# A change to a kernel

A Trainium2 kernel in raw Bass for eight cores. Each change is traced through the code before it is run; then its result is given, and at the end why.

## The inputs

From the reference program:

~~~python
kernel_name = 'mk_cond_seq_d4_seqx_r4_36b2bd'
~~~

The reference program's inputs, by name, type and shape, before any split over the cores:

~~~text
x: float32 [64, 64, 256]
cond_256: float32 [64, 64]
L0_cond_norm_w: float32 [256, 64]
L0_cond_up_w: float32 [2048, 256]
L0_cond_down_w: float32 [256, 1024]
L1_cond_attn_gamma_w: float32 [256, 64]
L1_cond_attn_beta_w: float32 [256, 64]
L1_cond_W_q: float32 [256, 256]
L1_cond_W_k: float32 [256, 256]
L1_cond_W_v: float32 [256, 256]
L1_cond_W_o: float32 [256, 256]
L1_cond_attn_alpha_w: float32 [256, 64]
L1_cond_ffn_gamma_w: float32 [256, 64]
L1_cond_ffn_beta_w: float32 [256, 64]
L1_cond_gate_w: float32 [1024, 256]
L1_cond_hidden_w: float32 [1024, 256]
L1_cond_out_w: float32 [256, 1024]
L1_cond_out_b: float32 [256]
L1_cond_ffn_alpha_w: float32 [256, 64]
L2_cond_weight: float32 [256]
L2_cond_bias: float32 [256]
L2_cond_lin_w: float32 [256, 64]
L2_cond_lin_b: float32 [256]
L3_cond_Wd: float32 [128, 256]
L3_cond_bd: float32 [128]
L3_cond_Wu: float32 [256, 128]
L3_cond_bu: float32 [256]
L3_cond_Wdd: float32 [32768, 64]
L3_cond_bdd: float32 [32768]
L3_cond_Wdu: float32 [32768, 64]
L3_cond_bdu: float32 [32768]
~~~

## The kernel

This version passes the check below. Parts that the changes do not touch are left out, as marked.

~~~python
from contextlib import ExitStack
import numpy as np
import concourse.bass as bass
from concourse import mybir
F32 = mybir.dt.float32
F32R = mybir.dt.float32r
BF16 = mybir.dt.bfloat16
I32 = mybir.dt.int32
ALU = mybir.AluOpType
ACT = mybir.ActivationFunctionType
P = 128
CORES = 8
BATCH, L, D = 64, 64, 256
# ... lines 14 to 17 left out
NB = BATCH // CORES
TOK = NB * L
DC = D // P
FC = FF // P
TILES = TOK // P
BLOCKS = 2
BT = TOK // BLOCKS
BS = NB // BLOCKS
QUARTERS = 4
QW = FF // QUARTERS
# ... lines 28 to 31 left out
PAIRS = NB // 2
MAGIC = 1.5 * 2.0 ** 23
SCORE_SCALE = (HEAD / D) ** 0.5
N_FA, N_BIAS, N_AA = range(3)
NAT = 3 * NB
# ... lines 37 to 39 left out
WARM_UP = (15, 3)
UP_01, UP_23, DOWN = range(3)
HYPER_PIECE = [3 + k for k in range(CHUNKS)]
def wait(eng, sem, value):
    if value > 0:
        eng.wait_ge(sem, value)
def three_pass(tensor, out, stationary, moving, start, stop):
    (s_hi, s_lo), (m_hi, m_lo) = stationary, moving
# ... lines 48 to 54 stand in the diff
    adapter = nc.dram_tensor("adapter_weights", (2 * NB, HYPER), F32, kind="Internal").ap()
    nat_dram = nc.dram_tensor("natural_rows", (NAT, D), F32, kind="Internal").ap()
    out_tiles = out.rearrange("(i p) d -> p i d", p=P)
    with ExitStack() as whole:
        def sem(name):
            return whole.enter_context(nc.semaphore(name))
        def sbuf(name, shape, dtype=F32, stack=whole):
            return stack.enter_context(nc.sbuf_tensor(name, shape, dtype))
        def bank(name):
            return whole.enter_context(nc.psum_tensor(name, [P, 512], F32))
        def shared(pad, *alternatives):
# ... lines 66 to 69 left out
            def room(shape, dtype):
                return -(-int(np.prod(shape[1:])) * (2 if dtype == BF16 else 4) // 32) * 32
            sbuf(pad, [P, max(sum(room(*t[1:]) for t in tensors) for tensors in alternatives) // 4])
            return made
        X = sbuf("X", [P, TILES, D])
        xn = sbuf("xn", [P, TILES, D])
# ... lines 76 to 82 left out
        CT = sbuf("CT", [P, 8, DC, NB])
# ... lines 84 to 86 left out
        sumsq = sbuf("sumsq", [P, TILES])
        rstd = sbuf("rstd", [P, TILES])
        mean_sq = sbuf("mean_sq", [P, TILES])
        minus_half = sbuf("minus_half", [P, 3])
        stats = sbuf("stats", [P, TILES, 6])
        moments = sbuf("moments", [P, TILES, 2])
# ... lines 93 to 99 left out
        v_bd = sbuf("v_bd", [P, NB, 2, HEAD, 8])
# ... lines 101 to 103 left out
        (ring,), (wd, wu) = shared(
            "ring_pad", [("ring", [P, SLOTS, PIECE], F32)], [("wd", [P, NB, D], F32), ("wu", [P, NB, D], F32)])
        (wa_hi, wa_lo), (km1, q1, o0, o1, hy_more, nat, nat_a), (base_in,) = shared(
            "up_pad",
            [(n, [P, QUARTERS, DC, 2 * QW], F32R) for n in ("wa_hi", "wa_lo")],
            [("km1", [P, 2, DC * BS, L], F32), ("q1", [P, DC * BS, 2, L], F32)]
            + [(n, [P, DC, BT], F32) for n in ("o0", "o1")] + [("hy_more", [P, 2, 2, 512], F32), ("nat", [P, TILES, 2, D], F32), ("nat_a", [P, TILES, D], F32)],
            [("base_in", [P, 4, D], F32)])
        (ones, ident_bf, absmax, q_step, q_inv, y_scale, part_max, abs_sum, w_scale, w_rec,
          gelu, quant, q_t, wd_q, _, condw_in, _, prod_01, a_hi, a_lo), (_, wc_raw), (wc_hi, wc_lo) = shared(
            "ffn_pad",
            [("ones", [P, P], F32), ("ident_bf", [P, P], BF16),
             *((n, [P, 8], F32) for n in ("absmax", "q_step", "q_inv", "y_scale")),
             ("part_max", [P, TILES, QUARTERS], F32), *((n, [P, 8], F32) for n in ("abs_sum", "w_scale", "w_rec")),
             ("gelu", [P, 3, QW], F32), ("quant", [P, 2, FF], BF16), ("q_t", [P, 2, FC, P], BF16), ("wd_q", [P, FC, D], BF16),
             ("after_weights", [P, 4 * D + 1016], F32),
             ("condw_in", [C, 7 * D], F32), ("after_condw", [P, D], F32), ("prod_01", [P, 2, FF], F32),
             ("a_hi", [P, TILES, DC, P], F32R), ("a_lo", [P, TILES, DC, P], F32R)],
            [("no_raw", [P, 3, PIECE], F32), ("wc_raw", [P, 3, PIECE], F32)],
            [("wc_hi", [P, 3, PIECE], F32R), ("wc_lo", [P, 3, PIECE], F32R)])
        (first, x_t1), (km0, prod_23), (act_hi, act_lo) = shared(
            "km_pad", [("first", [P, NB + P + DC * P], F32), ("x_t1", [P, DC, P], F32)],
            [("km0", [P, 2, DC * BS, L], F32), ("prod_23", [P, 2, FF], F32)],
            [(n, [P, FC, BT], F32R) for n in ("act_hi", "act_lo")])
        (q0, prob, prob_t), (silu, act_f, x_t, x_b, result, down) = shared(
# ... lines 129 to 133 left out
            + [("result", [P, TILES, D], F32), ("down", [P, 2, BT], F32)])
        km, q_half, attended = [km0, km1], [q0, q1], [o0, o1]
        prod = [prod_01[:, 0], prod_01[:, 1], prod_23[:, 0], prod_23[:, 1]]
        x_t_in = [first[:, NB + P:].rearrange("p (c t) -> p c t", c=DC), x_t1[:, :, :],
# ... lines 138 to 150 left out
        a_u = [bank_u0, bank_u1, bank_o]
# ... lines 152 to 159 left out
        ct_ps = bank_s[:, :].rearrange("p (w c j b) -> p w j c b", w=2, c=DC, j=4)[:, :, :, :, 0:NB]
        ct0_ps = [bank_p[:, 0:NB], bank_t[:, 0:NB]]
# ... lines 162 to 164 left out
        condw_ld, small_ld, base_ld, wb_ld = (
            sem(n) for n in ("condw_ld", "small_ld", "base_ld", "wb_ld"))
        x_ld = [sem(f"x_ld{g}") for g in range(BLOCKS)]
        first_ld, xt1_ld, xt_ld, up0_ld = sem("first_ld"), sem("xt1_ld"), sem("xt_ld"), sem("up0_ld")
        up_ld = [sem(f"up_ld{q}") for q in range(QUARTERS)]
        ffn_ld = [sem(f"ffn_ld{i}") for i in range(3)]
        ring_ld = [sem(f"ring_ld{s}") for s in range(SLOTS)]
        warm_zero, ident_made, ones_made, bd_ones_made, v_zero = (
# ... lines 173 to 179 stand in the diff
        sq_first, sq_made, sq_last = (sem(n) for n in ("sq_first", "sq_made", "sq_last"))
        half_made, mean_sq_made, rstd_made = sem("half_made"), sem("mean_sq_made"), sem("rstd_made")
        a_h_made, a_hi_made, a_lo_dve, a_lo_pool = (
# ... lines 183 to 189 stand in the diff
        n_xn_made, n_turned, n_hg_made, n_h_made, n_hi_made, n_lo_made = (
            sem("n_" + n) for n in ("xn_made", "turned", "hg_made", "h_made", "hi_made", "lo_made"))
        k_done, q_done, v_done, km_made, q_made, v_made = (
            sem("b_" + n) for n in ("k_done", "q_done", "v_done", "km_made", "q_made", "v_made"))
        score_done, max_done, shift_done, exp_done, p_turned, pt_made, pv_done = (
            sem("b_" + n) for n in ("score_done", "max_done", "shift_done", "exp_done", "p_turned", "pt_made", "pv_done"))
        recip_done, on_made, proj_done = sem("b_recip_done"), sem("b_on_made"), sem("b_proj_done")
        b_yt_made, b_resid_done = sem("b_yt_made"), sem("b_resid_done")
        c_up_done, silu_done, c_prod_done, act_hi_made, act_lo_made, c_y_done = (
            sem("c_" + n) for n in ("up_done", "silu_done", "prod_done", "act_hi_made", "act_lo_made", "y_done"))
        act_lo_last = sem("c_act_lo_last")
        lin_made = sem("nat_lin_made")
        cols_made, nat_turned, nat_rows_made, nat_st, nat_ld = (
            sem("nat_" + n) for n in ("cols_made", "turned", "rows_made", "st", "ld"))
        nat_a_ld, base_made = sem("nat_a_ld"), sem("base_made")
        c_bias_made, c_scaled, c_resid_done = sem("c_bias_made"), sem("c_scaled"), sem("c_resid_done")
        wd_ld, wu_ld = ([sem(f"{w}_ld{g}") for g in range(BLOCKS)] for w in ("wd", "wu"))
        c_used = sem("c_used")
        wd_made, wu_made, stats_done = sem("wd_made"), sem("wu_made"), sem("stats_done")
        d_xn_made, d_turned, d_xt_made, d_xb_made, d_down_done, d_relu_done, d_out_done, d_res_made, stored = (
            sem("d_" + n) for n in ("xn_made", "turned", "xt_made", "xb_made", "down_done", "relu_done", "out_done", "res_made",
# ... lines 211 to 215 left out
        def up_index(t, q):
            return 2 * QUARTERS * (t // 2) + 2 * q + t % 2
        def up_half(tensor, q, c):
            return tensor[:, q, c]
        def up_in(q, c):
            return slot_of(q // 2)[:, (q % 2) * 1024 + c * 512:(q % 2) * 1024 + (c + 1) * 512]
# ... lines 222 to 227 left out
        with nc.Block() as block:
            @block.sync
            def _(sp):
                def load(piece, source):
                    sp.dma_start(slot_of(piece), source).then_inc(ring_ld[piece % SLOTS], 16)
                def store_chunks(i):
                    sp.wait_ge(hy_made, 2 * i + 2)
                    for j in range(4):
                        rows = adapter[:, 2 * i * PIECE:(2 * i + 2) * PIECE].rearrange("r (k j n) -> r k j n", k=2, j=4)
                        sp.dma_start(rows[:, :, j], hy_rooms[i % HY_ROOMS][32 * j:32 * j + 2 * NB]).then_inc(hy_st[i % HY_ROOMS], 16)
                def load_hyper(k):
                    piece = HYPER_PIECE[k]
                    before = piece - SLOTS
# ... lines 241 to 247 stand in the diff
                        sp.wait_ge(wdq_made, 1)
                    else:
                        sp.wait_ge(hy_done, HYPER_PIECE.index(before) + 1)
                    load(piece, w_hyper[k])
                def load_ffn(i):
                    if i == 0:
                        sp.wait_ge(ct_rows_done, 1)
                    elif i == 1:
                        sp.wait_ge(quant_done, 2)
                    else:
                        sp.wait_ge(a_up_done, QUARTERS * TILES)
                    sp.dma_start(wc_raw[:, i], w_ffn[i]).then_inc(ffn_ld[i], 16)
                def load_x(g):
                    sp.dma_start(X[:, 2 * g:2 * g + 2], x[g]).then_inc(x_ld[g], 16)
                def load_up(q):
                    sp.dma_start(slot_of(q // 2)[:, (q % 2) * 1024:(q % 2 + 1) * 1024], w_up[q]).then_inc(up_ld[q], 16)
                sp.dma_start(first[:, :], first_in).then_inc(first_ld, 16)
                sp.dma_start(x_t1[:, :, :], x_turned_1).then_inc(xt1_ld, 16)
                load_x(0)
                for q in range(1, QUARTERS):
                    load_up(q)
                sp.dma_start(small[:, :], consts).then_inc(small_ld, 16)
                sp.dma_start(hb[1][:, :, :], x_turned).then_inc(xt_ld, 16)
                load_x(1)
                sp.dma_start(condw_in[:, :], cond_w).then_inc(condw_ld, 16)
# ... lines 273 to 275 left out
                sp.dma_start(wb[:, :, :, :].rearrange("p a c d -> p (a c d)"), w_attn).then_inc(wb_ld, 16)
# ... lines 277 to 287 left out
                for i in range(2, 6):
                    load_hyper(2 * i + 4)
                    if i == 3:
                        sp.wait_ge(nat_st, 16)
                        for s in range(2):
                            rows = nat_dram[(4 + s) * TILES:(5 + s) * TILES].rearrange("r d -> (r d)")
                            sp.dma_start(nat_a[s * L:(s + 1) * L].rearrange("p t d -> p (t d)"),
                                         rows.unsqueeze(0).to_broadcast([L, TILES * D])).then_inc(nat_a_ld, 16)
                    load_hyper(2 * i + 5)
                    store_chunks(i)
                sp.wait_ge(score_done, NB)
                sp.dma_start(base_in[:, :, :], w_base).then_inc(base_ld, 16)
                for s in range(2):
                    rows = nat_dram[s * 2 * TILES:(s + 1) * 2 * TILES].rearrange("r d -> (r d)")
                    sp.dma_start(nat[s * L:(s + 1) * L].rearrange("p t k d -> p (t k d)"),
                                 rows.unsqueeze(0).to_broadcast([L, TILES * 2 * D])).then_inc(nat_ld, 16)
                store_chunks(6)
                store_chunks(7)
                for i in range(HY_ROOMS):
                    sp.wait_ge(hy_st[i], 4 * 16 * (PAIRS_OF_CHUNKS // HY_ROOMS))
                for g in range(BLOCKS):
                    for part, (w, ld) in enumerate(((wd, wd_ld), (wu, wu_ld))):
                        rows = adapter[part * NB + g * BS:part * NB + (g + 1) * BS].rearrange("b (p f) -> p b f", p=P)
                        sp.dma_start(w[:, g * BS:(g + 1) * BS], rows).then_inc(ld[g], 16)
                for i in range(TILES):
                    sp.wait_ge(d_res_made, i + 1)
                    sp.dma_start(out_tiles[:, i], result[:, i]).then_inc(stored, 16)
                sp.wait_ge(stored, 16 * TILES)
            @block.gpsimd
            def _(pool):
# ... lines 318 to 323 left out
                pool.memset(minus_magic, -MAGIC).then_inc(half_made, 1)
# ... lines 325 to 343 left out
                def rsqrt_c(g):
                    pool.wait_ge(sq_made, TILES + g + 1)
# ... lines 346 to 358 left out
                def split_up(q):
                    for c in range(DC):
                        pool.wait_ge(up_hi_made, DC * q + c + 1)
                        pool.tensor_tensor(wa_lo[:, q, c], up_in(q, c), wa_hi[:, q, c].bitcast(F32), ALU.subtract).then_inc(up_lo_pool, 1)
                def split_a(t):
                    pool.wait_ge(a_hi_made, t + 1)
                    pool.tensor_tensor(a_lo[:, t], a_h[t % 2], a_hi[:, t].bitcast(F32), ALU.subtract).then_inc(a_lo_pool, 1)
                def natural_columns():
                    def columns(kind, c):
                        if kind == N_AA:
                            return nat_cols[:, c, 2 * NB:].rearrange("p (s t) -> p t s", s=2)
                        return nat_cols[:, c, 0:2 * NB].rearrange("p (s t k) -> p k t s", s=2, t=TILES)[:, kind]
# ... lines 371 to 375 left out
                        pool.tensor_scalar(CT[:, C_LIN, c], CT[:, C_LIN, c], l2_b[:, c:c + 1], l2_w[:, c:c + 1],
                                           ALU.add, ALU.mult).then_inc(lin_made, 1)
                    pool.tensor_tensor(l2_w2[:, :], l2_w, l2_w, ALU.mult).then_inc(lin_made, 1)
                    for c in range(DC):
                        pool.wait_ge(lin_made, DC + c + 1)
                        pool.tensor_scalar(CT[:, C_LIN, c], CT[:, C_LIN, c], l2_b[:, c:c + 1], None, ALU.add).then_inc(lin_made, 1)
                    for c in range(DC):
# ... lines 383 to 388 stand in the diff
                split_up(3)
                split_a(2)
                rsqrt_a(1)
                split_a(3)
                pool.memset(v_bd[:, :, :, :, :].rearrange("p a b c d -> p (a b c d)"), 0.0).then_inc(v_zero, 1)
                natural_columns()
                rsqrt_b(0)
                rsqrt_b(1)
                pool.wait_ge(n_h_made, BLOCKS)
                for i in range(3):
                    for half in range(2):
                        cols = slice(half * 1024, (half + 1) * 1024)
                        pool.wait_ge(ffn_hi_made, 2 * i + half + 1)
                        pool.tensor_tensor(wc_lo[:, i, cols], wc_raw[:, i, cols], wc_hi[:, i, cols].bitcast(F32),
                                           ALU.subtract).then_inc(ffn_lo_made, 1)
                rsqrt_c(0)
                def act_low(M):
                    m = M % FC
                    pool.wait_ge(act_hi_made, M + 1)
                    pool.tensor_tensor(act_lo[:, m], act_f[:, m % 2], act_hi[:, m].bitcast(F32), ALU.subtract).then_inc(act_lo_made, 1)
# ... lines 409 to 425 left out
            def _(act):
                act.dma_start(up_in(0, 0), w_up[0][:, 0:512]).then_inc(up0_ld, 16)
                act.dma_start(up_in(0, 1), w_up[0][:, 512:1024]).then_inc(up_ld[0], 16)
# ... lines 429 to 432 left out
                def up_high(q, c):
# ... lines 434 to 437 left out
                    act.activation(wa_hi[:, q, c], up_in(q, c), ACT.Identity).then_inc(up_hi_made, 1)
                def a_high(t):
                    act.wait_ge(a_h_made, DC * (t + 1))
                    act.activation(a_hi[:, t], a_h[t % 2], ACT.Identity).then_inc(a_hi_made, 1)
                def gelu_of(t, q):
                    n = up_index(t, q)
                    act.wait_ge(a_up_done, n + 1)
# ... lines 445 to 447 left out
                    act.activation(gelu[:, n % 3], a_u[n % 3][:, QW:2 * QW], ACT.Gelu, scale=rstd[:, t:t + 1]).then_inc(gelu_done, 1)
# ... lines 449 to 454 left out
                def quants(t):
                    act.wait_ge(round_done, t + 1)
                    wait(act, q_turned, t - 1)
                    if t == 0:
                        act.wait_ge(half_made, 2)
                    act.activation(quant[:, t % 2], prod[t], ACT.Identity, bias=minus_magic).then_inc(quant_done, 1)
                def quants_out(t):
                    act.wait_ge(q_turned, t + 1)
                    wait(act, a_down_done, t - 1)
                    act.activation(q_t[:, t % 2], turned_q.rearrange("p (b c) -> p b c", c=P), ACT.Identity).then_inc(qt_made, 1)
                def hyper_out(k):
                    act.wait_ge(hy_done, k + 1)
                    wait(act, hy_st[k // 2 % HY_ROOMS], 4 * 16 * (k // (2 * HY_ROOMS)))
                    act.activation(hy_rooms[k // 2 % HY_ROOMS][:, k % 2], bank_h[:, :], ACT.Copy, scale=0.1).then_inc(hy_made, 1)
                def ffn_high(i, half):
                    if i == half == 0:
                        act.wait_ge(a_resid_done, TILES)
                    act.wait_ge(ffn_ld[i], 16)
                    cols = slice(half * 1024, (half + 1) * 1024)
                    act.activation(wc_hi[:, i, cols], wc_raw[:, i, cols], ACT.Identity).then_inc(ffn_hi_made, 1)
                def norm_high(g):
                    act.wait_ge(n_h_made, BLOCKS + g + 1)
# ... lines 477 to 484 stand in the diff
                up_high(1, 0)
                up_high(1, 1)
                gelu_of(0, 0)
                gelu_of(1, 0)
                up_high(2, 0)
                up_high(2, 1)
                gelu_of(0, 1)
# ... lines 492 to 494 left out
                a_high(2)
                gelu_of(0, 2)
                a_high(3)
# ... lines 498 to 508 left out
                quants(0)
# ... lines 510 to 515 left out
                quants(1)
                quants_out(0)
                hyper_out(0)
# ... lines 519 to 527 left out
                hyper_out(1)
                gelu_of(3, 3)
                quants(2)
                hyper_out(2)
# ... lines 532 to 552 left out
                    act.activation(prob[:, b % 2], prob[:, b % 2], ACT.Exp).then_inc(exp_done, 1)
                def turned_out(b):
                    act.wait_ge(p_turned, b + 1)
                    wait(act, pv_done, b - 1)
                    act.activation(prob_t[:, b % 2], bank_p[:, :], ACT.Identity).then_inc(pt_made, 1)
                def squares_b(g):
                    act.wait_ge(b_resid_done, g + 1)
# ... lines 560 to 566 stand in the diff
                squares(2, sq_made)
                for b in range(NB):
                    if b == 3:
                        keys_out(1)
                    if b == 7:
                        squares_b(0)
                    if b >= 1:
                        turned_out(b - 1)
                    exponent(b)
                    if b == 0:
                        values_out(0)
                        act.wait_ge(a_resid_done, 4)
                        squares(3, sq_made)
# ... lines 580 to 586 stand in the diff
                        act.wait_ge(nat_rows_made, 1)
                        act.dma_start(nat_dram, nat_rows[0:NAT, :]).then_inc(nat_st, 16)
                    if b < 6:
                        ffn_high(*divmod(b, 2))
# ... lines 591 to 597 stand in the diff
                    wait(act, c_prod_done, M - 1)
                    act.activation(silu[:, m % 2], c_u[m % 2][:, 0:BT], ACT.Silu).then_inc(silu_done, 1)
                def act_high(g, m):
                    M = g * FC + m
                    act.wait_ge(c_prod_done, M + 1)
                    if M == BLOCKS * FC - 1:
                        act.wait_ge(c_y_done, DC)
                    else:
# ... lines 606 to 612 left out
                for g in range(BLOCKS):
                    for m in range(FC):
                        silu_of(g, m)
                        act_high(g, m)
                        if g == 0 and m in HYPER_AT_C:
                            hyper_out(HYPER_AT_C[m])
# ... lines 619 to 626 left out
                        act.wait_ge(d_xt_made, DC * T + c + 1)
                        act.activation(x_b[:, g, c, tok], x_t[:, g, c, tok], ACT.Identity, bias=b_up[:, c:c + 1]).then_inc(d_xb_made, 1)
                def results_out(T):
                    g, i = divmod(T, 2)
                    act.wait_ge(d_out_done, T + 1)
                    act.activation(result[:, T], d_out[g][i][:, 0:D], ACT.Copy).then_inc(d_res_made, 1)
                bias_up(0)
                bias_up(1)
# ... lines 635 to 643 stand in the diff
                results_out(3)
            @block.vector
            def _(dve):
                steps = [0]
                def step(ins):
                    steps[0] += 1
                    ins.then_inc(step_done, 1)
                    dve.wait_ge(step_done, steps[0])
                def split_up(q, c):
                    dve.wait_ge(up_hi_made, DC * q + c + 1)
                    dve.tensor_tensor(wa_lo[:, q, c], up_in(q, c), wa_hi[:, q, c].bitcast(F32), ALU.subtract).then_inc(up_lo_dve, 1)
                def a_scale(t):
                    if t == 0:
                        dve.wait_ge(first_ld, 16)
                        dve.wait_ge(ct0_done, 1)
                    elif t == 1:
                        dve.wait_ge(xt1_ld, 16)
                    elif t == 2:
                        dve.wait_ge(xt_ld, 16)
                    if t >= 2:
                        dve.wait_ge(a_hi_made, t - 1)
                        if t == 2:
                            dve.wait_ge(a_lo_dve, 1)
                        else:
                            dve.wait_ge(a_lo_pool, 1)
                    for c in range(DC):
                        dve.scalar_tensor_tensor(out=a_h[t % 2][:, c].rearrange("p (b l) -> p b l", l=L),
                                                 in0=ct0_ps[c][:, 2 * t:2 * t + 2].unsqueeze(2).to_broadcast([P, 2, L]), scalar=1.0,
                                                 in1=x_t_in[t][:, c].rearrange("p (b l) -> p b l", l=L),
                                                 op0=ALU.add, op1=ALU.mult).then_inc(a_h_made, 1)
                def gate(t, q):
                    n = up_index(t, q)
                    dve.wait_ge(gelu_done, n + 1)
                    dve.scalar_tensor_tensor(out=prod[t][:, q * QW:(q + 1) * QW], in0=a_u[n % 3][:, 0:QW], scalar=rstd[:, t:t + 1],
                                             in1=gelu[:, n % 3], op0=ALU.mult, op1=ALU.mult).then_inc(prod_done, 1)
                def largest(t, q):
                    n = up_index(t, q)
                    dve.wait_ge(prod_done, n + 1)
                    dve.tensor_reduce(part_max[:, t, q:q + 1], prod[t][:, q * QW:(q + 1) * QW], mybir.AxisListType.X, ALU.max,
                                      apply_absolute_value=True).then_inc(part_done, 1)
                def scale_back(t):
                    one = slice(t, t + 1)
                    dve.tensor_tensor(y_scale[:, one], q_step[:, one], w_scale[:, 0:1], ALU.mult).then_inc(y_scale_made, 1)
                def quantise(t):
                    one = slice(t, t + 1)
                    dve.wait_ge(part_done, up_index(t, QUARTERS - 1) + 1)
# ... lines 690 to 697 left out
                    dve.tensor_scalar(prod[t], prod[t], q_inv[:, one], MAGIC, ALU.mult, ALU.add).then_inc(round_done, 1)
                def a_residual(t):
                    dve.wait_ge(a_down_done, t + 1)
                    dve.wait_ge(y_scale_made, t + 1)
# ... lines 702 to 715 left out
                    dve.tensor_tensor(h4, bank_t[:, :].rearrange("p (c b l) -> p c b l", c=DC, l=L),
                                      CT[:, gamma, :, seqs].unsqueeze(3).to_broadcast([P, DC, BS, L]), ALU.mult).then_inc(n_hg_made, 1)
                    dve.wait_ge(n_hg_made, n + 1)
                    dve.tensor_tensor(h4, h4, CT[:, beta, :, seqs].unsqueeze(3).to_broadcast([P, DC, BS, L]),
                                      ALU.add).then_inc(n_h_made, 1)
                def condition_low(g):
                    dve.wait_ge(n_hi_made, g + 1)
# ... lines 723 to 732 stand in the diff
                def quantise_weights(i):
                    down_in, wd_flat = slot_of(DOWN), wd_q[:, :, :].rearrange("p a b -> p (a b)")
                    if i == 0:
                        dve.wait_ge(w_rec_made, 1)
                        step(dve.tensor_scalar(down_in, down_in, w_rec[:, 0:1], MAGIC, ALU.mult, ALU.add))
                    elif i == 1:
                        step(dve.tensor_scalar(wd_flat, down_in, MAGIC, 1.0, ALU.subtract, ALU.min))
                    else:
                        dve.tensor_scalar(wd_flat, wd_flat, -1.0, None, ALU.max).then_inc(wdq_made, 1)
                for q in range(QUARTERS):
# ... lines 743 to 745 left out
                    if q == 1:
                        a_scale(2)
                        a_scale(3)
# ... lines 749 to 773 left out
                largest(3, 2)
                a_residual(1)
                gate(2, 3)
                largest(2, 3)
                normalise("B", 0)
                quantise(2)
                condition("B", 0)
# ... lines 781 to 786 stand in the diff
                    dve.wait_ge(score_done, b + 1)
                    dve.tensor_reduce(row_max, scores, mybir.AxisListType.X, ALU.max).then_inc(max_done, 1)
                    dve.wait_ge(max_done, b + 1)
                    wait(dve, p_turned, b - 1)
                    dve.tensor_tensor(prob[:, b % 2].rearrange("p (r a l) -> p r a l", r=2, l=L), scores,
                                      row_max.unsqueeze(3).to_broadcast([P, 2, 4, L]), ALU.subtract).then_inc(shift_done, 1)
                def attend(p):
# ... lines 794 to 817 left out
                for b in range(NB):
# ... lines 819 to 835 left out
                def activate(g, m):
                    M = g * FC + m
# ... lines 838 to 863 left out
                def layer_norm(T):
                    dve.wait_ge(rstd_made, rstd_index_d(T))
                    dve.tensor_scalar(xn[:, T], X[:, T], moments[:, T, 0:1], rstd[:, T:T + 1], ALU.subtract,
                                      ALU.mult).then_inc(d_xn_made, 1)
                def d_condition(T):
                    g, i = divmod(T, 2)
                    dve.wait_ge(d_turned, max(T + 1, 2))
                    if T == 0:
                        dve.wait_ge(lin_made, 2 * DC + 1)
                    for c in range(DC):
                        dve.scalar_tensor_tensor(
                            out=x_t[:, g, c, i * P:(i + 1) * P].rearrange("p (b l) -> p b l", l=L),
                            in0=d_turn_bank[T][:, c * BT + i * P:c * BT + (i + 1) * P].rearrange("p (b l) -> p b l", l=L), scalar=l2_w2[:, c:c + 1],
                            in1=CT[:, C_LIN, c, 2 * T:2 * T + 2].unsqueeze(2).to_broadcast([P, 2, L]),
                            op0=ALU.mult, op1=ALU.add).then_inc(d_xt_made, 1)
# ... lines 879 to 897 left out
                for m in range(FC):
# ... lines 899 to 905 left out
                    if m == 4:
                        layer_norm(0)
                        layer_norm(1)
# ... lines 909 to 913 left out
                    if m == 6:
                        d_condition(0)
                        d_condition(1)
                last = BLOCKS * FC - 1
                dve.wait_ge(act_hi_made, last + 1)
                dve.tensor_tensor(act_lo[:, last % FC], act_f[:, last % 2], act_hi[:, last % FC].bitcast(F32), ALU.subtract).then_inc(act_lo_last, 1)
                whole_weights(1, 1, 0)
                c_residual(2)
                layer_stats(2)
# ... lines 923 to 932 stand in the diff
                    for _ in range(WARM_UP[part]):
                        pe.matmul(bank_h[:, :], quant[:, 0, 0:P], quant[:, 0, 0:512], start=True, stop=True)
                def conditions():
                    pe.wait_ge(condw_ld, 16)
                    pe.wait_ge(small_ld, 16)
                    pe.matmul(bank_s[0:32, 0:D], cond2[0:C, :], condw_in[:, 0:D], start=True, stop=True)
                    pe.matmul(bank_s[0:32, D:2 * D], cond2[0:C, :], condw_in[:, 0:D], start=True, stop=True)
# ... lines 940 to 947 left out
                    ins.then_inc(ct_done, 1)
                def up(t, q):
                    n = up_index(t, q)
                    if q == 0:
                        pe.wait_ge(a_hi_made, t + 1)
                        if t > 0:
                            pe.wait_ge(a_lo_pool, t)
# ... lines 955 to 980 stand in the diff
                    for f in range(FC):
                        ins = pe.transpose(turned_q[:, f * P:(f + 1) * P], quant[:, t % 2, f * P:(f + 1) * P], ident_bf[:, :])
                    ins.then_inc(q_turned, 1)
                def a_down(t):
                    pe.wait_ge(qt_made, t + 1)
                    if t == 0:
                        pe.wait_ge(wdq_made, 1)
                        pe.wait_ge(step_done, CT_STEPS)
                    wait(pe, a_resid_done, t)
# ... lines 990 to 992 left out
                def hyper(k):
                    pe.wait_ge(*loaded(HYPER_PIECE[k]))
                    wait(pe, hy_made, k)
                    for j in range(4):
                        ins = pe.matmul(bank_h[32 * j:32 * (j + 1), :], cond2[:, :], slot_of(HYPER_PIECE[k])[:, j * 512:(j + 1) * 512],
                                        start=True, stop=True)
                    ins.then_inc(hy_done, 1)
# ... lines 1000 to 1025 left out
                def queries(g):
                    if g == 0:
                        pe.wait_ge(prod_done, QUARTERS * (TILES - 1) + 2)
# ... lines 1029 to 1039 left out
                def score(b):
# ... lines 1041 to 1044 left out
                    if b == 0:
                        pe.wait_ge(prod_done, QUARTERS * TILES)
# ... lines 1047 to 1054 left out
                def turn_probs(b):
                    pe.wait_ge(exp_done, b + 1)
                    wait(pe, pt_made, b)
                    if b == 0:
                        pe.wait_ge(qt_made, TILES)
# ... lines 1060 to 1098 left out
                def natural_turn():
                    pe.wait_ge(cols_made, 3 * DC)
                    pe.wait_ge(a_resid_done, TILES)
# ... lines 1102 to 1108 left out
                def c_up(g, m):
                    M = g * FC + m
# ... lines 1111 to 1114 left out
                    if M == 0:
                        pe.wait_ge(ffn_lo_made, 4)
                        pe.wait_ge(shift_done, NB)
                    if M == 1:
                        pe.wait_ge(pt_made, NB)
# ... lines 1120 to 1126 left out
                def c_down(M, i):
                    g, f = divmod(M, FC)
                    tok = slice(i * P, (i + 1) * P)
                    w_hi, w_lo = (w[:, 2].rearrange("p (f d) -> p f d", d=D) for w in (wc_hi, wc_lo))
                    if M < BLOCKS * FC - 1:
                        pe.wait_ge(act_lo_made, M + 1)
                    else:
                        pe.wait_ge(act_lo_last, 1)
                    if M == 0:
                        pe.wait_ge(ffn_lo_made, 6)
                        if i == 1:
                            pe.wait_ge(on_made, PAIRS - 1)
                    elif f == 0:
                        pe.wait_ge(c_scaled, i + 1)
                    ins = three_pass(pe, c_y[i][:, 0:D], (act_hi[:, f, tok], act_lo[:, f, tok]), (w_hi[:, f], w_lo[:, f]),
                                     f == 0, f == FC - 1)
                    if f == FC - 1:
                        ins = ins.then_inc(c_y_done, 1)
                    return ins
                def c_out(M):
                    for i in range(2):
                        ins = c_down(M, i)
                    if M % FC < FC - 1:
                        ins.then_inc(c_used, 1)
                def d_turn(T):
                    i = T % 2
                    pe.wait_ge(d_xn_made, T + 1)
                    for c in range(DC):
                        ins = pe.transpose(d_turn_bank[T][:, c * BT + i * P:c * BT + (i + 1) * P], xn[:, T, c * P:(c + 1) * P], ident[:, :])
                    ins.then_inc(d_turned, 1)
# ... lines 1157 to 1184 left out
                def d_up(T):
                    g, i = divmod(T, 2)
                    pe.wait_ge(d_relu_done, T + 1)
                    pe.wait_ge(wu_made, T + 1)
                    for s in range(2):
                        rows, tok = slice(s * L, (s + 1) * L), slice((2 * i + s) * L, (2 * i + s + 1) * L)
                        ins = pe.matmul(d_out[g][i][rows, 0:D], down[:, g, tok], wu[:, 2 * T + s], start=False, stop=True)
                    ins.then_inc(d_out_done, 1)
                pe.wait_ge(warm_zero, 1)
                warm_up(0)
                pe.wait_ge(first_ld, 16)
                for c in range(DC):
                    rows = slice(c * C, (c + 1) * C)
# ... lines 1198 to 1209 stand in the diff
                conditions_turn()
                up(3, 0)
                up(2, 1)
                pe.wait_ge(ones_made, 1)
                pe.wait_ge(abs_made, 2)
                pe.matmul(bank_g[:, 0:1], ones[:, :], abs_sum[:, 0:1], start=True, stop=False)
                pe.matmul(bank_g[:, 0:1], ones[:, :], abs_sum[:, 1:2], start=False, stop=True).then_inc(abs_summed, 1)
                hyper(0)
                quants_turn(0)
                up(3, 1)
                quants_turn(1)
                up(2, 2)
                a_down(0)
                up(3, 2)
                a_down(1)
                up(2, 3)
                hyper(1)
                up(3, 3)
                b_turn(0)
                hyper(2)
                quants_turn(2)
                keys(0)
                hyper(3)
# ... lines 1233 to 1235 left out
                for b in range(NB):
# ... lines 1237 to 1241 left out
                        turn_probs(b - 1)
                    if b == 2:
                        b_turn(1)
                    if b >= 2:
                        attend(b - 2)
                    if b == 3:
                        queries(1)
# ... lines 1249 to 1255 stand in the diff
                        natural_turn()
# ... lines 1257 to 1263 stand in the diff
                    if M in HYPER_AT_C:
                        hyper(HYPER_AT_C[M])
                    if 3 <= M < FC or FC + 3 <= M < FC + 4:
                        c_out(M - 3)
                    if M >= FC + 4:
                        c_down(M - 3, 0)
                    if M == 3:
                        b_out(1)
                    if M == 6:
                        c_turn(1)
                    if M == FC - 1:
                        c_out(M - 2)
                    if M == FC:
                        c_out(FC - 2)
                        c_out(FC - 1)
                    if M == FC + 6:
# ... lines 1280 to 1289 stand in the diff
                d_down(0)
# ... lines 1291 to 1301 stand in the diff
                d_straight(3)
                d_up(3)
def kernel(**inputs):
    import concourse.bacc as bacc
    from concourse.bass_utils import run_bass_kernel_spmd
    def chunked(w_t):
        return w_t.reshape(-1, P, w_t.shape[1]).transpose(1, 0, 2)
# ... lines 1309 to 1319 left out
    w_up = i["L0_cond_up_w"].T.reshape(DC, P, 2, QUARTERS, QW).transpose(3, 1, 0, 2, 4).reshape(QUARTERS, P, DC * 2 * QW)
# ... lines 1321 to 1335 left out
    for core in range(CORES):
        seqs = slice(core * NB, (core + 1) * NB)
# ... lines 1338 to 1340 left out
        for part in range(2):
            small[part * C:(part + 1) * C, part * NB:(part + 1) * NB] = cond_t
        small[:, 32:43], small[:, 43:47] = vectors, masks
        turned = tokens.reshape(BLOCKS, BT, DC, P).transpose(0, 3, 2, 1)
        first = np.zeros((P, NB + P + DC * P), np.float32)
        for c in range(DC):
            first[c * C:(c + 1) * C, 0:NB], first[c * C:(c + 1) * C, NB:NB + P] = cond_t, norm_w[c * P:(c + 1) * P].T
        first[:, NB + P:] = turned[0, :, :, 0:P].reshape(P, DC * P)
# ... lines 1349 to 1357 left out
    return np.concatenate([result.results[core]["out"].reshape(NB, L, D) for core in range(CORES)])
~~~

## The check

Each version is built for the chip and then run in the instruction-level simulator with its race detector on. The run must end, and the outputs must be finite and agree with the reference within bounds. A version can fail by a data race, a semaphore race, a deadlock, NaN or inf, wrong values, a read of memory that it has not written, or a refusal by the build. The simulator fills memory that was never written with NaN and refuses most reads of bytes that still belong to an earlier tile.

## Change 1, to the kernel above

~~~diff
--- before.py
+++ after.py
@@ -48,7 +48,7 @@
     tensor.matmul(out, s_hi, m_hi, start=start, stop=False)
     tensor.matmul(out, s_hi, m_lo, start=False, stop=False)
     return tensor.matmul(out, s_lo, m_hi, start=False, stop=stop)
-HYPER_AT_B, HYPER_AT_C = {b: 4 + b for b in range(NB)}, {1: 13, 3: 14, 5: 15}
+HYPER_AT_B, HYPER_AT_C = {b: 3 + b for b in range(1, NB)}, {0: 12, 1: 13, 3: 14, 5: 15}
 HY_ROOMS = 4
 QUERY, KEY, VALUE = range(3)
 def build(nc, x, x_turned, x_turned_1, first_in, consts, cond_w, w_up, w_down, w_attn, w_ffn, w_hyper, w_base, out):
@@ -173,7 +173,7 @@
             sem(n) for n in ("warm_zero", "ident_made", "ones_made", "bd_ones_made", "v_zero"))
         ct0_done, ct_rows_done, ct_rows_made, ct_done, tanh_made, step_done = (
             sem(n) for n in ("ct0_done", "ct_rows_done", "ct_rows_made", "ct_done", "tanh_made", "step_done"))
-        up_hi_made, up_lo_dve, up_lo_pool = sem("up_hi_made"), sem("up_lo_dve"), sem("up_lo_pool")
+        up_hi_made, up_lo_first, up_lo_dve, up_lo_pool = sem("up_hi_made"), sem("up_lo_first"), sem("up_lo_dve"), sem("up_lo_pool")
         abs_made, abs_summed, w_rec_made, wdq_made = (
             sem("abs_made"), sem("abs_summed"), sem("w_rec_made"), sem("wdq_made"))
         ffn_hi_made, ffn_lo_made = sem("ffn_hi_made"), sem("ffn_lo_made")
@@ -183,7 +183,7 @@
             sem(n) for n in ("a_h_made", "a_hi_made", "a_lo_dve", "a_lo_pool"))
         a_up_done, gelu_done, prod_done, part_done, absmax_done, small_done, round_done, quant_done = (
             sem("a_" + n) for n in ("up_done", "gelu_done", "prod_done", "part_done", "absmax_done", "small_done", "round_done", "quant_done"))
-        y_scale_made = sem("a_y_scale_made")
+        y_scale_made, quant_last = sem("a_y_scale_made"), sem("a_quant_last")
         q_turned, qt_made, a_down_done, a_resid_done = sem("q_turned"), sem("qt_made"), sem("a_down_done"), sem("a_resid_done")
         hy_done, hy_made = sem("hy_done"), sem("hy_made")
         hy_st = [sem(f"hy_st{i}") for i in range(HY_ROOMS)]
@@ -241,7 +241,8 @@
                     if before < 0:
                         pass
                     elif before == UP_01:
-                        sp.wait_ge(up_lo_dve, 2 * DC)
+                        sp.wait_ge(up_lo_first, 1)
+                        sp.wait_ge(up_lo_dve, 2 * DC - 1)
                     elif before == UP_23:
                         sp.wait_ge(up_lo_pool, 2 * DC)
                     elif before == DOWN:
@@ -383,6 +384,8 @@
                         pool.tensor_copy(columns(N_FA, c), by_tile(C_FA, c)).then_inc(cols_made, 1)
                         pool.tensor_copy(columns(N_AA, c), by_tile(C_AA, c)).then_inc(cols_made, 1)
                         pool.tensor_scalar(columns(N_BIAS, c), by_tile(C_FA, c), out_b[:, c:c + 1], None, ALU.mult).then_inc(cols_made, 1)
+                pool.wait_ge(up_hi_made, 1)
+                pool.tensor_tensor(wa_lo[:, 0, 0], up_in(0, 0), wa_hi[:, 0, 0].bitcast(F32), ALU.subtract).then_inc(up_lo_first, 1)
                 split_a(1)
                 rsqrt_a(0)
                 split_up(2)
@@ -477,8 +480,8 @@
                     act.activation(h_hi[g][:, :, :], h[:, :, :], ACT.Identity).then_inc(n_hi_made, 1)
                 up_high(0, 0)
                 a_high(0)
+                a_high(1)
                 up_high(0, 1)
-                a_high(1)
                 act.wait_ge(x_ld[0], 16)
                 squares(0, sq_first)
                 squares(1, sq_first)
@@ -560,7 +563,6 @@
                     squares(2 * g, sq_made)
                 keys_out(0)
                 hyper_out(3)
-                quants(3)
                 queries_out(0)
                 quants_out(3)
                 act.wait_ge(a_resid_done, 3)
@@ -580,7 +582,8 @@
                     if b == 3:
                         queries_out(1)
                         values_out(1)
-                    hyper_out(HYPER_AT_B[b])
+                    if b > 0:
+                        hyper_out(HYPER_AT_B[b])
                     if b == 1:
                         act.wait_ge(nat_turned, 1)
                         act.activation(nat_rows[0:NAT, :], bank_t[0:NAT, 0:D], ACT.Identity).then_inc(nat_rows_made, 1)
@@ -591,7 +594,7 @@
                 turned_out(7)
                 norm_high(0)
                 act.activation(warm[:, 0:1], ones_bd[:, 0:1], ACT.Silu)
-                hyper_out(12)
+                hyper_out(11)
                 def silu_of(g, m):
                     M = g * FC + m
                     act.wait_ge(c_up_done, M + 1)
@@ -635,9 +638,9 @@
                 relu(0)
                 relu(1)
                 results_out(0)
-                results_out(1)
                 bias_up(2)
                 relu(2)
+                results_out(1)
                 bias_up(3)
                 relu(3)
                 results_out(2)
@@ -723,10 +726,9 @@
                     dve.tensor_tensor(h_lo[g][:, :, :], h[:, :, :], h_hi[g][:, :, :].bitcast(F32), ALU.subtract).then_inc(n_lo_made, 1)
                 dve.memset(quant[:, 0, 0:512], 0.0).then_inc(warm_zero, 1)
                 a_scale(0)
-                split_up(0, 0)
+                a_scale(1)
                 dve.wait_ge(a_hi_made, 1)
                 dve.tensor_tensor(a_lo[:, 0], a_h[0], a_hi[:, 0].bitcast(F32), ALU.subtract).then_inc(a_lo_dve, 1)
-                a_scale(1)
                 split_up(0, 1)
                 split_up(1, 0)
                 split_up(1, 1)
@@ -781,6 +783,9 @@
                 gate(3, 3)
                 largest(3, 3)
                 quantise(3)
+                dve.wait_ge(round_done, TILES)
+                dve.wait_ge(q_turned, 2)
+                dve.tensor_scalar(quant[:, 1], prod[3], MAGIC, None, ALU.subtract).then_inc(quant_last, 1)
                 def shift(b):
                     scores = s_ps.rearrange("p r (a l) -> p r a l", l=L)
                     row_max = s_max[:, b % 2].rearrange("p (r a) -> p r a", r=2)
@@ -923,10 +928,10 @@
                 c_residual(3)
                 layer_stats(3)
                 layer_norm(2)
+                d_condition(2)
+                layer_norm(3)
+                d_condition(3)
                 whole_weights(1, 1, 1)
-                layer_norm(3)
-                d_condition(2)
-                d_condition(3)
             @block.tensor
             def _(pe):
                 def warm_up(part):
@@ -955,26 +960,28 @@
                     wait(pe, prod_done, n - 2)
                     for c in range(DC):
                         if t == 0 and q < 2:
-                            pe.wait_ge(up_lo_dve, DC * q + c + 1)
+                            pe.wait_ge(up_lo_dve, DC * q + c)
                         if t == 0 and q >= 2:
                             pe.wait_ge(up_lo_pool, DC * (q - 2) + c + 1)
                         ins = three_pass(pe, a_u[n % 3][:, :], (a_hi[:, t, c], a_lo[:, t, c]),
                                          (wa_hi[:, q, c], wa_lo[:, q, c]), c == 0, c == DC - 1)
                     ins.then_inc(a_up_done, 1)
-                def first_up():
+                def first_ups():
                     hi, lo = ([w[:, 0, c] for c in range(DC)] for w in (wa_hi, wa_lo))
-                    pe.wait_ge(a_hi_made, 1)
                     pe.wait_ge(up_hi_made, 1)
-                    pe.matmul(a_u[0][:, :], a_hi[:, 0, 0], hi[0], start=True, stop=False)
-                    pe.wait_ge(up_lo_dve, 1)
-                    pe.matmul(a_u[0][:, :], a_hi[:, 0, 0], lo[0], start=False, stop=False)
+                    for t in range(2):
+                        pe.wait_ge(a_hi_made, t + 1)
+                        pe.matmul(a_u[t][:, :], a_hi[:, t, 0], hi[0], start=True, stop=False)
+                        pe.wait_ge(up_lo_first, 1)
+                        pe.matmul(a_u[t][:, :], a_hi[:, t, 0], lo[0], start=False, stop=False)
+                        pe.wait_ge((a_lo_dve, a_lo_pool)[t], 1)
+                        pe.matmul(a_u[t][:, :], a_lo[:, t, 0], hi[0], start=False, stop=False)
                     pe.wait_ge(up_hi_made, 2)
-                    pe.matmul(a_u[0][:, :], a_hi[:, 0, 1], hi[1], start=False, stop=False)
-                    pe.wait_ge(a_lo_dve, 1)
-                    for c in range(DC):
-                        pe.matmul(a_u[0][:, :], a_lo[:, 0, c], hi[c], start=False, stop=False)
-                    pe.wait_ge(up_lo_dve, DC)
-                    pe.matmul(a_u[0][:, :], a_hi[:, 0, 1], lo[1], start=False, stop=True).then_inc(a_up_done, 1)
+                    for t in range(2):
+                        pe.matmul(a_u[t][:, :], a_hi[:, t, 1], hi[1], start=False, stop=False)
+                        pe.matmul(a_u[t][:, :], a_lo[:, t, 1], hi[1], start=False, stop=False)
+                        pe.wait_ge(up_lo_dve, 1)
+                        pe.matmul(a_u[t][:, :], a_hi[:, t, 1], lo[1], start=False, stop=True).then_inc(a_up_done, 1)
                 def quants_turn(t):
                     pe.wait_ge(quant_done, t + 1)
                     wait(pe, qt_made, t)
@@ -1198,12 +1205,10 @@
                     ins = pe.matmul(ct0_ps[c], first[rows, NB:NB + P], first[rows, 0:NB], start=True, stop=True)
                 ins.then_inc(ct0_done, 1)
                 warm_up(1)
-                for q in range(QUARTERS):
+                first_ups()
+                for q in range(1, QUARTERS):
                     for t in range(2):
-                        if (t, q) == (0, 0):
-                            first_up()
-                        else:
-                            up(t, q)
+                        up(t, q)
                 conditions()
                 up(2, 0)
                 pe.wait_ge(ident_made, 3)
@@ -1249,7 +1254,8 @@
                         values(1)
                     if b == 6:
                         b_out(0)
-                    hyper(HYPER_AT_B[b])
+                    if b > 0:
+                        hyper(HYPER_AT_B[b])
                     if b == 2:
                         keys(1)
                     if b == 1:
@@ -1257,7 +1263,7 @@
                 c_turn(0)
                 turn_probs(7)
                 attend(6)
-                hyper(12)
+                hyper(11)
                 attend(7)
                 for M in range(BLOCKS * FC):
                     c_up(*divmod(M, FC))
@@ -1280,10 +1286,10 @@
                         d_turn(0)
                         d_turn(1)
                 last = BLOCKS * FC - 1
-                for M in (last - 2, last - 1):
-                    c_down(M, 0)
+                c_down(last - 2, 0)
                 for M in (last - 6, last - 5, last - 4):
                     c_down(M, 1)
+                c_down(last - 1, 0)
                 c_down(last, 0)
                 for M in range(last - 3, last + 1):
                     c_down(M, 1)
@@ -1291,11 +1297,11 @@
                 d_down(1)
                 d_straight(0)
                 d_up(0)
+                d_turn(2)
                 d_straight(1)
-                d_up(1)
-                d_turn(2)
                 d_turn(3)
                 d_down(2)
+                d_up(1)
                 d_down(3)
                 d_straight(2)
                 d_up(2)
~~~

### Trace

**Step 1. Hunks in order.**
- HYPER_AT_B becomes {1..7: 4..10}. HYPER_AT_C gains 0: 12.
- New semaphores `up_lo_first` and `quant_last`.
- The sync guard before overwriting UP_01 becomes `up_lo_first` >= 1 plus `up_lo_dve` >= 3.
- Pool gains the subtract for `wa_lo[:, 0, 0]`.
- Scalar: `a_high(1)` moves before `up_high(0, 1)`. `quants(3)` is removed. `hyper_out` is skipped at b = 0, and the trailing one is 11. `results_out(1)` moves after `relu(2)`.
- Vector: `a_scale(1)` moves up and `split_up(0, 0)` goes. A `tensor_scalar` into `quant[:, 1]` is added after `quantise(3)`. In the tail, `d_condition(2)` precedes `layer_norm(3)`, and `whole_weights(1, 1, 1)` comes last.
- Tensor: `up` waits for one less on `up_lo_dve`. `first_up` becomes `first_ups` over banks `a_u[0]` and `a_u[1]`. The start loop runs q = 1..3. The hyper calls shift, and the `c_down` tail and the D tail are reordered.

**Step 2. Hyper numbering.** Tensor issues 0..3, then 4..10 for b = 1..7, then 11, then 12 at M = 0, 13 at M = 1, 14 at M = 3 and 15 at M = 5. Scalar issues `hyper_out` in the same order: 3 before the loop, 4..10 inside it, 11 after it, 12 after `act_high(0, 0)`. `hyper(k)` waits `hy_made` >= k, and `hyper_out(k)` waits `hy_done` >= k + 1. The two sequences agree. `store_chunks(5)` needs `hy_made` >= 12, reached with `hyper_out(11)`, and nothing before that on the printed tensor or scalar lines needs `base_ld` or `nat_ld`. The numbering is consistent.

**Step 3. Who makes `wa_lo[:, 0, 0]`, and is its input loaded?** Pool waits `up_hi_made` >= 1, which `up_high(0, 0)` increments on completing its read of `up_in(0, 0)`. The load wait itself lies in left-out lines 434 to 437, but the scalar read depends on the same bytes, so pool's read follows the load too. Operands are SBUF only, legal for pool. `first_ups` waits `up_lo_first` >= 1 before reading it. Later tensor reads are `up(2, 0)` and `up(3, 0)`, which come after that wait on the same queue.

**Step 4. Counts on `up_lo_dve`.** Vector now issues (0,1), (1,0), (1,1): values 1, 2, 3. `first_ups` waits 1 for (0,1). `up(0, 1)` waits DC·1 + c = 2 and then 3, matching (1,0) and (1,1). Sync waits 3 and `up_lo_first` before overwriting the UP_01 slot, so every subtract reading it is covered.

**Step 5. `a_h`, `a_hi` and `a_lo` for t = 0 and 1.** Can the early `a_scale(1)` hang or clobber something? It waits `xt1_ld` and writes `a_h[1]`, a different room from `a_h[0]`. `a_high(1)` waits `a_h_made` >= 4, which comes from `a_scale(0)` and `a_scale(1)`, both ahead of any vector wait on scalar. Vector then waits `a_hi_made` >= 1 and makes `a_lo[:, 0]`. Pool's `split_a(1)` waits `a_hi_made` >= 2 and raises `a_lo_pool` to 1, and `first_ups` at t = 1 waits for that. `a_scale(2)` waits `a_hi_made` >= 1 and `a_lo_dve` >= 1, and `a_scale(3)` waits 2 and `a_lo_pool` >= 1. No cycle appears.

**Step 6. Two open accumulation groups.** `first_ups` opens a group in `a_u[0]` and then one in `a_u[1]` before closing the first. The Trainium skill's PSUM page says a start clears written bits over its own bank × quadrants only. `a_u = [bank_u0, bank_u1, bank_o]` are separate banks, so neither start disturbs the other. Each group holds six products: hi·hi, hi·lo and lo·hi for each of c = 0 and 1. `a_up_done` reaches 1 for t = 0 and 2 for t = 1, as `up_index` expects.

**Step 7. The new vector instruction.** `dve.tensor_scalar(quant[:, 1], prod[3], MAGIC, None, ALU.subtract)` reads fp32 SBUF and writes bf16 SBUF, which is legal. The `round_done` >= 4 wait covers the rounding of `prod[3]`. `q_turned` >= 2 says tile 1's transposes have finished reading `quant[:, 1]`. The bytes are sound, and the completion goes to `quant_last`.

**Step 8. Who consumes `quant_last`, and what replaces the fourth `quant_done`?** `quant_done` is incremented in `quants(t)`: `act.activation(quant[:, t % 2], prod[t], ...).then_inc(quant_done, 1)`. Printed calls are `quants(0)`, `quants(1)` and `quants(2)`. The fourth, `quants(3)`, is deleted. The maximum of `quant_done` is therefore 3.
The consumer, `quants_turn(t)`, opens with `pe.wait_ge(quant_done, t + 1)`. Its lines stand in the diff as unchanged context, followed by `wait(pe, qt_made, t)` and the transposes, with no branch for t = 3. No printed line waits on `quant_last`.

**Step 9. Is tile 3 turned through this function?** The call is in left-out lines (1233 to 1235 or 1237 to 1241), so it is not seen. Scalar still runs `quants_out(3)`, which does `act.wait_ge(q_turned, t + 1)`, that is >= 4. `q_turned` is raised once per `quants_turn`; the printed calls give t = 0, 1 and 2. The fourth raise must come from `quants_turn(3)`, which waits `quant_done` >= 4.
With 3 as the maximum, tensor stops there. Scalar stops at `q_turned` >= 4 and never reaches `squares(2, sq_made)` or the b loop. Vector stops at its waits on `a_down_done` 4 or on scores. Sync stops in `store_chunks` for lack of `hy_made`. No other queue can raise `quant_done`. The left-out lines are unchanged, and a second `quants(3)` hidden there would have made five increments in the passing code.

**Step 10. D tail.** Vector: `layer_norm(2)`, then `d_condition(2)` waiting `d_turned` >= 3. Tensor issues `d_turn(2)` after `d_up(0)`, which needs `wu_made` >= 1 and `d_relu_done` >= 1, neither behind that vector wait. `d_turn(3)` needs `layer_norm(3)`, issued after `d_condition(2)`. `d_straight(2)` needs `bias_up(2)`, behind `results_out(0)`, itself fed by `d_up(0)`. `results_out(1)` is behind `relu(2)`, fed by `d_down(2)`, and then `d_up(1)` follows. No cycle is printed.

**Step 11. `c_down` tail.** `c_down(last - 1, 0)` moves after the i = 1 trips of M = 9, 10 and 11. c_y[0] still receives 13, 14, 15 and c_y[1] receives 9..15, each ascending, so start and stop flags keep their places. Nothing breaks here.

**Step 12. Weighing.** The start-up, hyper and tail changes trace clean on the printed lines. The lost fourth `quant_done` is met on every schedule: the value is produced under `quant_last`, while the reader still asks for `quant_done` >= 4. No race, bad read or refusal was found ahead of it. The forecast is that tensor and scalar will stall around the turn of tile 3 and the run will not end.

Verdict before the run: it deadlocks (chance of passing: 3 in 100).

### Result

The version deadlocked.

~~~text
DeadlockException: Deadlock detected!
simulate(): machine quiescent with 8 timeline(s) still parked — deadlock:
  Core 0: PE is stuck at I-1354 (EventSemaphore, just before kernel.py:989): a_quant_done (Sem159) is 3 and must be >= 4. Everything found on this core that adds to it has run; ACT I-427 (Activation, kernel.py:463) is the last in program order.
  Core 0: SP is stuck at I-97 (DMACopy, kernel.py:232): hy_done (Sem166) is 4 and must be >= 5. PE I-1414 (Matmult, kernel.py:1004) would add 1, but comes 53 instructions after I-1354, where PE is stuck; 11 more instructions would add to it.
  Core 0: DVE is stuck at I-839 (TensorReduce, kernel.py:793): b_score_done (Sem184) is 0 and must be >= 1. PE I-1370 (Matmult, kernel.py:1059) would add 1, but comes 14 instructions after I-1354, where PE is stuck; 7 more instructions would add to it.
  Core 0: PL is stuck at I-232 (TensorScalarPtr, kernel.py:335): sq_made (Sem143) is 2 and must be >= 4. ACT I-446 (Activation, kernel.py:435) would add 1, but comes 2 instructions after I-443, where ACT is stuck; 3 more instructions would add to it.
  Core 0: ACT is stuck at I-443 (EventSemaphore, just before kernel.py:467): q_turned (Sem162) is 3 and must be >= 4. PE I-1362 (Matmult, kernel.py:989) would add 1, but comes 8 instructions after I-1354, where PE is stuck.
~~~

## Trying a fix

Step 8 found this: PE is stuck on a_quant_done, 3 against >= 4, inside quants_turn(3), and step 9 explains ACT's q_turned, 3 against >= 4. The reader must follow its producer to quant_last. The other printed reader, load_ffn(1), needs only 2 and stands.

~~~diff
--- before.py
+++ after.py
@@ -984,5 +984,8 @@
                         pe.matmul(a_u[t][:, :], a_hi[:, t, 1], lo[1], start=False, stop=True).then_inc(a_up_done, 1)
                 def quants_turn(t):
-                    pe.wait_ge(quant_done, t + 1)
+                    if t == TILES - 1:
+                        pe.wait_ge(quant_last, 1)
+                    else:
+                        pe.wait_ge(quant_done, t + 1)
                     wait(pe, qt_made, t)
                     for f in range(FC):
~~~

Vector raises quant_last after round_done >= 4 and q_turned >= 2, both reached before tile 3 is turned, so the transposes read finished bytes and q_turned can reach 4. Tiles 0 to 2 keep their waits, and no count changes. The risk is a left-out line that relied on Scalar's removed wait for round_done, or a race in the reordered tail that the stall hid. The printed lines show neither, so a pass is likely. Chance of passing: 87 in 100.

The patched version passed the check.

The run confirms that the fourth turn was held only by its semaphore; the patched version passed in the simulator, and it was not run on a chip. The patch cures the fault: tile 3 now waits for the write of its own values, with no more order than that read needs. It gives up no part of the change. No run tested the start-up, hyper or tail hunks alone, so none is proven singly.

## Why change 1 failed

The deciding rule comes from the code and the result: a wait for a count that its issued increments never reach does not end. A chip would hang too (not run). The Trainium skill's page on debugging hangs names an unsatisfiable semaphore wait as a cause.

Before the change, `quants(t)` served all four tiles, so one semaphore counted every tile's write, and the wait for `t + 1` in the helper fitted each call.

The trace in hindsight. The cause was reached correctly, and step 8 decided it. Step 9 has a false statement: "Sync stops in `store_chunks` for lack of `hy_made`". The message shows SP at a load waiting for `hy_done` >= 5 with 4 present, which is `sp.wait_ge(hy_done, HYPER_PIECE.index(before) + 1)` in `load_hyper`. Of its two guesses for vector, the scores were right.

Step 9 inferred the call `quants_turn(3)` from left-out lines, and the message's stuck PE wait settles it. Step 3 left the load wait to left-out lines. The recounts in steps 2, 4, 5 and 11 hold. The patched version keeps those hunks and passes, so the start-up, hyper and tail orders raise no fault together in the simulator.

To carry over. When one iteration's producer moves to another engine under a new semaphore, count the increments left on the old one. Compare them with the largest value that any wait on it still asks for, parameterised waits in unchanged helper functions included.
